# A change to a kernel

A Trainium2 kernel in raw Bass. Each change is traced through the code before it is run; then its result is given, and at the end why.

## The inputs

From the reference program:

~~~python
kernel_name = 'mk_seq_preln_d1_jaxref_r8_4bca52'
_drawn_inputs = setup_inputs
def setup_inputs(seed: int=0):
    np.random.seed(seed)
    _w = jnp.asarray
    def _L0_attn_setup():
        import jax, jax.numpy as jnp
        import numpy as np
        ROPE_BASE = 10000.0
        def _rope_tables(T, head_dim, dtype):
            inv_freq = 1.0 / ROPE_BASE ** (jnp.arange(0, head_dim, 2, dtype=jnp.float32) / head_dim)
            freqs = jnp.arange(T, dtype=jnp.float32)[:, None] * inv_freq[None, :]
            freqs = jnp.repeat(freqs, 2, axis=-1)
            return (jnp.cos(freqs).astype(dtype), jnp.sin(freqs).astype(dtype))
        def _rotate_half(x):
            x = x.reshape(x.shape[:-1] + (-1, 2))
            x1, x2 = (x[..., 0], x[..., 1])
            return jnp.stack((-x2, x1), axis=-1).reshape(x.shape[:-2] + (-1,))
        def _apply_rope(x, cos, sin):
            return x * cos[None, None] + _rotate_half(x) * sin[None, None]
        key = jax.random.key(seed)
        k1, k2, k3 = jax.random.split(key, 3)
        B, T, C = (4, 256, 128)
        x = jax.random.normal(k1, (B, T, C), dtype=jnp.float32)
        W_attn = jax.random.normal(k2, (C, 3 * C), dtype=jnp.float32) * 0.02
        W_proj = jax.random.normal(k3, (C, C), dtype=jnp.float32) * 0.02
        return {'x': x, 'W_attn': W_attn, 'W_proj': W_proj}
    _L0_attn_in = _L0_attn_setup()
    def _L0_ffn_setup():
        import jax, jax.numpy as jnp
        import numpy as np
        from jax.scipy.special import logsumexp
        EPS = 1e-06
        SINKHORN_ITERS = 8
        TEMPERATURE = 1.0
        def sinkhorn(logits):
            t = jnp.log(jnp.clip(logits, EPS)) / TEMPERATURE
            for _ in range(SINKHORN_ITERS):
                t = t - logsumexp(t, axis=-2, keepdims=True)
                t = t - logsumexp(t, axis=-1, keepdims=True)
            return jnp.exp(t)
        key = jax.random.key(seed)
        k1, k2, k3 = jax.random.split(key, 3)
        b, n, d, e, h = (4, 512, 128, 8, 1)
        x = jax.random.normal(k1, (b, n, d), dtype=jnp.float32)
        gate_w = jax.random.normal(k2, (h, d, e), dtype=jnp.float32)
        experts = jax.random.normal(k3, (e, d, d), dtype=jnp.float32) * 0.02
        return {'x': x, 'gate_w': gate_w, 'experts': experts}
    _L0_ffn_in = _L0_ffn_setup()
    _d = {'L0_attn_x': _L0_attn_in['x'], 'L0_attn_W_attn': _L0_attn_in['W_attn'], 'L0_attn_W_proj': _L0_attn_in['W_proj'], 'L0_ffn_gate_w': _L0_ffn_in['gate_w'], 'L0_ffn_experts': _L0_ffn_in['experts']}
    _x0 = _d['L0_attn_x']
    _d['L0_attn_x'] = jax.random.normal(jax.random.fold_in(jax.random.key(seed), 1), (8, 512, 128), dtype=_x0.dtype)
    del _x0
    return _d
def setup_inputs(seed=0):
    import zlib
    import numpy as np
    out = dict(_drawn_inputs(seed))
    spreads = {}
    factors = {'L0_attn_W_attn': 5.65, 'L0_attn_W_proj': 3.685}
    for name, (base, spread) in spreads.items():
        noise = np.random.default_rng([zlib.crc32(name.encode()), seed]).standard_normal(out[name].shape)
        drawn = base * np.exp(spread * noise) if base else spread * noise
        out[name] = jnp.asarray(drawn.astype(out[name].dtype))
    for name, factor in factors.items():
        out[name] = (out[name] * factor).astype(out[name].dtype)
    return out
~~~

## The kernel

This version passes the check below.

~~~python
import numpy as np
import concourse.bass as bass
from concourse import mybir
from contextlib import ExitStack
F32 = mybir.dt.float32
BF16 = mybir.dt.bfloat16
U32 = mybir.dt.uint32
ACT = mybir.ActivationFunctionType
ALU = mybir.AluOpType
AX = mybir.AxisListType
B, T, C = 8, 512, 128
H, HD = 16, 8
E = 8
P = 128
TB = T // P
PAIRS = H // 2
TOPK = T // E
SINKHORN_ITERS = 8
LN_EPS = 1e-5
CLIP_EPS = 1e-6
Q_PART = [0, 0, 0, 1, 1, 2]
K_PART = [0, 1, 2, 0, 1, 0]
HEAD_ROWS = len(Q_PART) * HD
ROWS_K = 2 * HEAD_ROWS
MAX_ROW = ROWS_K
ALL_K = MAX_ROW + 4
VS = HD + 1
VKB = H * VS + 32
STEP = [("u", 0), ("x", 0), ("n", 0), ("u", 1), ("v", 0), ("n", 1), ("u", 2), ("mx", 0), ("v", 1),
        ("u", 3), ("c", 0), ("v", 3), ("u", 4), ("c", 1), ("c", 2), ("v", 2), ("u", 5), ("c", 3), ("c", 4),
        ("x", 1), ("u", 6), ("c", 5), ("ot", 0), ("u", 7), ("c", 6), ("x", 2), ("u", 8), ("c", 7),
        ("c", 8), ("u", 9), ("x", 3), ("c", 9)]
LAST_V = [i for kind, i in STEP if kind == "v"][-1]
EXTRAS = {(0, 1): "xnT n", (0, 2): "q n", (0, 3): "qs n", (1, 0): "yT p", (1, 1): "k n",
          (1, 2): "ks n", (1, 3): "v n", (2, 1): "proj p", (3, 2): "xn2T p", (3, 3): "logits p"}
ROTATE = {(1, "u", 0): 0, (1, "c", 9): 1}
CUT = {(1, "v", 1): (0, 0), (1, "c", 3): (0, 1), (1, "c", 7): (0, 2),
       (2, "u", 1): (1, 0), (2, "v", 3): (1, 1), (2, "c", 3): (1, 2)}
SUBTRACT = {(1, "c", 0): (0, 0), (1, "c", 4): (0, 1), (2, "u", 2): (1, 0), (2, "c", 0): (1, 1)}
NORMALIZE = (0, "u", 3)
STATISTICS2, RSTD2_AT, NORMALIZE2 = (2, "u", 7), (3, "u", 0), (3, "u", 5)
UNITS = [[(3, i, 0)] for i in range(4)] + [[(2, i, 0), (0, i, 3 * P)] for i in range(4)] + \
        [[(1, 2 * i, 0), (1, 2 * i + 1, 2 * P)] for i in range(2)]
NU = len(UNITS)
CHUNKS = [[(i, 0, 0)] for i in range(4)] + [[(i, 1, 0), (i, 3, 3 * P)] for i in range(4)] + \
         [[(2 * i, 2, 0), (2 * i + 1, 2, 2 * P)] for i in range(2)]
NC = len(CHUNKS)
AT = {(i, kb): (c, col) for c, parts in enumerate(CHUNKS) for i, kb, col in parts}
BANK = [0, 1, 2, 0, 1, 2, 0, 1, 2, 1]
BACK = [4, 2, 4, 3, 3, 3, 3, 3, 3, 2]
NZ = 8
ZEROED = {0: 2, 1: 6, 3: 6, 2: 8}
def _shared_bank_order():
    order = []
    for s in range(4):
        for kind, i in STEP:
            if kind == "x" and (s, i) in EXTRAS:
                order.append(EXTRAS[s, i])
            elif kind == "mx":
                order.append(f"mx{s}")
            elif kind == "ot":
                order.append(f"ot{s - 1}" if s > 0 else "ot3 p")
    return order
MISC = _shared_bank_order()
MISC_START = ["xnT n", "q n", "qs n", "k n", "ks n", "v n"]
MISC_END = ["ot3 p", "yT p", "proj p", "xn2T p", "logits p"]
PREV = sum(m.endswith("p") for m in MISC)
NEXT = sum(m.endswith("n") for m in MISC)
class Batch:
    def __init__(self, b, par, prev=True, nxt=True, order=MISC):
        self.b, self.par, self.prev, self.nxt = b, par, prev, nxt
        self.order = [m.split()[0] for m in order
                      if (prev or not m.endswith("p")) and (nxt or not m.endswith("n"))]
        if order is MISC_START:
            self.base = 0
        elif order is MISC_END:
            self.base = b * len(MISC) + len(MISC_START) - PREV - NEXT
        elif not prev:
            self.base = len(MISC_START)
        else:
            self.base = b * len(MISC) + (len(MISC_START) - PREV)
    def extra(self, s, x):
        name, _, kind = EXTRAS.get((s, x), "").partition(" ")
        return name if (kind == "n" and self.nxt) or (kind == "p" and self.prev) else None
    def misc(self, name):
        return self.base + self.order.index(name)
def build(nc, x_in, w_qkv, w_swap, w_proj, gate_w, experts, rope, tri, ident, small, out):
    ctx = ExitStack()
    with ctx:
        def sb(name, shape, dt=F32):
            return ctx.enter_context(nc.sbuf_tensor(name, shape, dt))
        def sem(name):
            return ctx.enter_context(nc.semaphore(name))
        WQKV = sb("WQKV", [P, 3 * C])
        WSWAP = sb("WSWAP", [P, 2 * C])
        WPROJ = sb("WPROJ", [P, C])
        WGATE = sb("WGATE", [P, E])
        WEXP = sb("WEXP", [P, E, C])
        ROPE = sb("ROPE", [P, 4, T])
        TRI = sb("TRI", [P, T])
        IDF = sb("IDF", [P, P])
        IDB = sb("IDB", [P, P], BF16)
        SMALL = sb("SMALL", [P, T + 2 + E])
        RANKC = sb("RANKC", [P, 2], BF16)
        ONES = sb("ONES", [P, P])
        NHALF = sb("NHALF", [P, B * TB])
        ONER = sb("ONER", [2, PAIRS * T], BF16)
        X = sb("X", [P, B * TB, C])
        LG = sb("LG", [P, B * TB, E])
        QP = [sb(f"QP{i}", [P, PAIRS, T], BF16) for i in range(2)]
        KZ = [[sb(f"KZ{i}{h}", [P, PAIRS, T], BF16) for h in range(2)] for i in range(2)]
        VP = [sb(f"VP{i}", [P, TB * VKB]) for i in range(2)]
        PT = [sb(f"PT{i}", [P, NC, T]) for i in range(2)]
        XN = sb("XN", [P, TB, C])
        XNT = sb("XNT", [P, T])
        ST = sb("ST", [P, B * TB, 6])
        MV = sb("MV", [P, B * TB, 2])
        RSTD = sb("RSTD", [P, B * TB])
        TC = sb("TC", [P, T])
        TS = sb("TS", [P, T])
        RES = [sb(f"RES{w}", [P, T]) for w in range(2)]
        PARTS = [sb(f"PARTS{w}", [P, 3, T], BF16) for w in range(2)]
        MX = [sb(f"MX{i}", [P, 16]) for i in range(2)]
        NMX = sb("NMX", [P, 8, 2, 2], BF16)
        JUNK = [sb(f"JUNK{i}", [P, T], BF16) for i in range(3)]
        OT = sb("OT", [P, T])
        RSUM = sb("RSUM", [P, TB, 4])
        Y = sb("Y", [P, TB, C])
        YT = sb("YT", [P, T])
        XN2 = sb("XN2", [P, TB, C])
        ST2 = sb("ST2", [P, TB, 6])
        MV2 = sb("MV2", [P, TB, 2])
        RSTD2 = sb("RSTD2", [P, TB])
        XN2S = sb("XN2S", [P, T])
        KT = sb("KT", [P, B, TB, E])
        PROD = sb("PROD", [P, TB, B, E])
        SCALED = sb("SCALED", [P, B, TB, E])
        RINV = sb("RINV", [P, B * TB])
        RSC = sb("RSC", [P, B * TB])
        CSC = sb("CSC", [P, B, E])
        GT = sb("GT", [B * E, T])
        TOPV = sb("TOPV", [B * E, 8])
        TOPI8 = sb("TOPI8", [B * E, 8], U32)
        TOPF = sb("TOPF", [B * E, 2, TOPK])
        IT = sb("IT", [P, B * E // 2])
        OH = [sb(f"OH{i}", [P, T], BF16) for i in range(2)]
        KEY = sb("KEY", [P, B * TB, E])
        KMAX = sb("KMAX", [P, B * TB])
        HARD = sb("HARD", [P, B * TB, E])
        W = sb("W", [P, B * TB * E])
        XS = [sb(f"XS{i}", [P, T]) for i in range(2)]
        PA = [sb(f"PA{i}", [P, 4, C]) for i in range(2)]
        SS = [sb(f"SS{i}", [P, 4, C]) for i in range(2)]
        S2 = [sb(f"S2{i}", [P, 2, C]) for i in range(2)]
        O1 = [sb(f"O1{i}", [P, C]) for i in range(2)]
        OUTB = [sb(f"OUTB{i}", [P, TB, C]) for i in range(2)]
        CHB = ctx.enter_context(nc.psum_tensor("CHB", [P, 3 * T], F32))
        ROWB = ctx.enter_context(nc.psum_tensor("ROWB", [P, 3 * T], F32))
        CH = [CHB[:, T * i:T * i + T] for i in range(3)]
        ROWP = [ROWB[:, T * i:T * i + T] for i in range(3)]
        EXPB = [CHB[:, 0:2 * T], ROWB[:, 0:2 * T]]
        PVB = ctx.enter_context(nc.psum_tensor("PVB", [P, T], F32))
        MB = ctx.enter_context(nc.psum_tensor("MB", [P, T], F32))
        MBH = MB[:, :].bitcast(BF16)
        MB4 = MB[:, :].rearrange("p (a c) -> p a c", a=TB)
        xn2_dram = nc.dram_tensor("xn2_scratch", [B, P, T], F32, kind="Internal").ap()
        scratch = nc.dram_tensor("parts_scratch", [2, 2, 2, 3, HD, PAIRS, T], BF16, kind="Internal").ap()
        ident_loaded = sem("ident_loaded")
        x_first = sem("x_first_loaded")
        x_rest = sem("x_rest_loaded")
        weights = sem("weights_loaded")
        built = sem("constants_built")
        one_rows = sem("one_rows_loaded")
        rows_ready = sem("score_rows_ready")
        row_max = sem("row_max_done")
        nmax_high = sem("minus_max_high")
        nmax_ready = sem("minus_max_ready")
        chunk_ready = sem("score_chunk_ready")
        exp_done = sem("exp_done")
        causal_done = sem("causal_done")
        pv_done = sem("pv_done")
        pv_copied = sem("pv_copied")
        misc_full = sem("misc_full")
        misc_free = sem("misc_free")
        ln_stats = sem("ln_stats")
        ln_rstd = sem("ln_rstd")
        xn_ready = sem("xn_ready")
        ln2_stats = sem("ln2_stats")
        ln2_rstd = sem("ln2_rstd")
        xn2_ready = sem("xn2_ready")
        resid = [sem("q_residual"), sem("k_residual")]
        part = [sem("q_part"), sem("k_part")]
        xn2_saved = sem("xn2_saved")
        stored = [sem("q_stored"), sem("k_stored")]
        loaded = [sem("q_loaded"), sem("k_loaded")]
        sink_prod = sem("sinkhorn_product")
        sink_sum = sem("sinkhorn_sum")
        gt_ready = sem("gates_transposed")
        topi_ready = sem("top_indices")
        it_ready = sem("indices_transposed")
        onehot = sem("onehot_ready")
        onehot_used = sem("onehot_used")
        w_ready = sem("weights_of_experts")
        xs_ready = [sem("xn2_even_loaded"), sem("xn2_odd_loaded")]
        y_full = sem("expert_outputs")
        pa_ready = sem("upper_experts_weighted")
        lower = sem("lower_experts_added")
        tile_out = sem("tile_out")
        out_saved = [sem("out_even_saved"), sem("out_odd_saved")]
        block = ctx.enter_context(nc.Block())
        def batches(eng, one):
            one(Batch(0, 0, prev=False))
            with eng.Fori(1, B - 2, 2) as i:
                one(Batch(i, 1))
                one(Batch(i + 1, 0))
            one(Batch(B - 1, 1, nxt=False))
        @block.sync
        def _(sp):
            xv = x_in.rearrange("b (t p) c -> b p t c", p=P)
            Xv = [X[:, TB * b:TB * b + TB, :] for b in range(B)]
            sp.dma_start(Xv[0], xv[0]).then_inc(x_first, 16)
            sp.dma_start(IDF[:, :], ident).then_inc(ident_loaded, 16)
            sp.dma_start(WQKV[:, :], w_qkv).then_inc(weights, 16)
            sp.dma_start(WSWAP[:, :], w_swap).then_inc(weights, 16)
            sp.dma_start(ROPE[:, :, :], rope).then_inc(weights, 16)
            sp.dma_start(TRI[:, :], tri).then_inc(weights, 16)
            sp.dma_start(WPROJ[:, :], w_proj).then_inc(weights, 16)
            sp.dma_start(WGATE[:, :], gate_w).then_inc(weights, 16)
            sp.dma_start(SMALL[:, :], small).then_inc(weights, 16)
            for b in range(1, B):
                sp.dma_start(Xv[b], xv[b]).then_inc(x_rest, 16)
            sp.dma_start(WEXP[:, :, :], experts.rearrange("e d o -> d e o")).then_inc(weights, 16)
            sp.wait_ge(built, 8)
            for i in range(2):
                for h in range(2):
                    r = MAX_ROW + 2 * h
                    sp.dma_start(KZ[i][h][r:r + 2, :, :].rearrange("p a t -> p (a t)"),
                                 ONER[:, :]).then_inc(one_rows, 16)
            def trip(b, par, w, used):
                sp.wait_ge(part[w], 3 * b + 3)
                if used:
                    sp.wait_ge(chunk_ready, 4 * NC * (b - 1))
                sc = scratch[w, par]
                for h in range(2):
                    sp.dma_start(sc[h].rearrange("n d a t -> (d a) n t"),
                                 PARTS[w][64 * h:64 * h + 64, :, :]).then_inc(stored[w], 16)
                sp.wait_ge(stored[w], 32 * b + 32)
                for h in range(2):
                    rows = (QP[par] if w == 0 else KZ[par][h])[:, :, :].rearrange("p a t -> p (a t)")
                    for i, n in ((0, 3), (1, 2), (2, 1)):
                        slot = Q_PART.index(i)
                        r = HEAD_ROWS * h + HD * slot
                        if w == 0:
                            src = sc[h, i].rearrange("d a t -> d (a t)")
                            src = bass.AP(tensor=src.tensor, offset=src.offset,
                                          ap=[[0, n]] + [list(x) for x in src.ap])
                        else:
                            src = sc[h, 0:n].rearrange("n d a t -> (n d) (a t)")
                        sp.dma_start(rows[r:r + HD * n, :], src).then_inc(loaded[w], 16)
            trip(0, 0, 0, False)
            trip(0, 0, 1, False)
            def one(bt):
                if bt.nxt:
                    trip(bt.b + 1, 1 - bt.par, 0, bt.prev)
                    trip(bt.b + 1, 1 - bt.par, 1, bt.prev)
                if bt.prev:
                    save_xn2(bt)
            def save_xn2(bt):
                sp.wait_ge(misc_free, bt.misc("xn2T") + 1)
                sp.dma_start(xn2_dram[bass.ds(bt.b - 1, 1), :, :].rearrange("a p t -> p (a t)"),
                             XN2S[:, :]).then_inc(xn2_saved, 16)
            batches(sp, one)
            save_xn2(Batch(B, 0, order=MISC_END))
            sp.wait_ge(xn2_saved, 16 * B)
            def load_xn2(b, par):
                sp.dma_start(XS[par][:, :], xn2_dram[bass.ds(b, 1), :, :].rearrange("a p t -> p (a t)")
                             ).then_inc(xs_ready[par], 16)
            def store(b, par):
                sp.wait_ge(tile_out, 4 * b + 4)
                sp.dma_start(out[bass.ds(b, 1), :, :].rearrange("b (t p) c -> p (b t) c", p=P),
                             OUTB[par][:, :, :]).then_inc(out_saved[par], 16)
            load_xn2(0, 0)
            load_xn2(1, 1)
            with sp.Fori(0, B - 3, 2) as i:
                for par in range(2):
                    store(i + par, par)
                    load_xn2(i + 2 + par, par)
            store(B - 2, 0)
            store(B - 1, 1)
            sp.wait_ge(out_saved[0], 8 * B)
            sp.wait_ge(out_saved[1], 8 * B)
        @block.tensor
        def _(pe):
            def misc(bt, name):
                n = bt.misc(name)
                if not isinstance(n, int) or n > 0:
                    pe.wait_ge(misc_free, n)
            def score_rows(b, par, s, u):
                n = 4 * NU * b + NU * s + u
                if s == 0 and u == 0:
                    pe.wait_ge(loaded[0], 96 * b + 96)
                    pe.wait_ge(loaded[1], 96 * b + 96)
                if not isinstance(b, int) or n >= BACK[u]:
                    pe.wait_ge(row_max, n + 1 - BACK[u])
                for qb, i, col in UNITS[u]:
                    pair, keys = 2 * s + i // 2, P * (qb + 1)
                    last = pe.matmul(ROWP[BANK[u]][:, col:col + keys], QP[par][0:ROWS_K, pair, P * qb:keys],
                                     KZ[par][i % 2][0:ROWS_K, pair, 0:keys], start=True, stop=True)
                last.then_inc(rows_ready, 1)
            def chunk(b, par, s, c, bt):
                n = 4 * NC * b + NC * s + c
                if c == 0:
                    pe.wait_ge(misc_free, bt.misc(f"mx{s}") + 1)
                if not isinstance(b, int) or n >= BACK[c]:
                    pe.wait_ge(exp_done, n + 1 - BACK[c])
                for i, kb, col in CHUNKS[c]:
                    pair, n = 2 * s + i // 2, T - P * kb
                    last = pe.matmul(CH[BANK[c]][:, col:col + n], KZ[par][i % 2][0:ALL_K, pair, P * kb:P * kb + P],
                                     QP[par][0:ALL_K, pair, P * kb:T], start=True, stop=True)
                last.then_inc(chunk_ready, 1)
            def values(b, par, s, kb):
                pe.wait_ge(causal_done, NZ * (4 * b + s) + ZEROED[kb])
                if kb == 0 and not (isinstance(b, int) and 4 * b + s == 0):
                    pe.wait_ge(pv_copied, 4 * b + s)
                for i in range(4):
                    c, col = AT[i, kb]
                    v = VKB * kb + VS * (4 * s + i)
                    last = pe.matmul(PVB[32 * i:32 * i + 32, P * kb:T], VP[par][:, v:v + 32],
                                     PT[s % 2][:, c, col:col + T - P * kb],
                                     start=(kb == 0), stop=(kb == LAST_V))
                if kb == LAST_V:
                    last.then_inc(pv_done, 1)
            def transposes(src):
                for t in range(TB):
                    last = pe.transpose(MB[:, P * t:P * t + P], src(t), IDF[:, :])
                return last
            def out_transposed(bt, b, s, name):
                misc(bt, name)
                pe.wait_ge(pv_copied, 4 * b + s + 1)
                transposes(lambda t: OT[:, P * t:P * t + P]).then_inc(misc_full, 1)
            def max_rows(bt, b, s):
                misc(bt, f"mx{s}")
                pe.wait_ge(nmax_ready, 4 * b + s + 1)
                for j in range(2):
                    for qb in range(TB):
                        col = T * j + P * qb
                        last = pe.transpose(MBH[MAX_ROW:MAX_ROW + 4, col:col + P],
                                            NMX[:, 2 * qb + j, :, :].rearrange("p h n -> p (h n)"), IDB[:, :])
                last.then_inc(misc_full, 1)
            def xn_transposed(bt):
                misc(bt, "xnT")
                pe.wait_ge(xn_ready, bt.b + 2)
                transposes(lambda t: XN[:, t, :]).then_inc(misc_full, 1)
            def project(bt, name, weight):
                misc(bt, name)
                pe.matmul(MB[:, :], weight, XNT[:, :], start=True, stop=True).then_inc(misc_full, 1)
            def q(bt): project(bt, "q", WQKV[:, 0:C])
            def qs(bt): project(bt, "qs", WSWAP[:, 0:C])
            def k(bt): project(bt, "k", WQKV[:, C:2 * C])
            def ks(bt): project(bt, "ks", WSWAP[:, C:2 * C])
            def by_tiles(bt, name, src, weight, n):
                misc(bt, name)
                for t in range(TB):
                    last = pe.matmul(MB[:, n * t:n * t + n], src[:, P * t:P * t + P], weight,
                                     start=True, stop=True)
                last.then_inc(misc_full, 1)
            def v(bt): by_tiles(bt, "v", XNT, WQKV[:, 2 * C:3 * C], C)
            def y_transposed(bt):
                misc(bt, "yT")
                transposes(lambda t: Y[:, t, :]).then_inc(misc_full, 1)
            def proj(bt): by_tiles(bt, "proj", YT, WPROJ[:, :], C)
            def xn2_transposed(bt):
                misc(bt, "xn2T")
                pe.wait_ge(xn2_ready, bt.b)
                transposes(lambda t: XN2[:, t, :]).then_inc(misc_full, 1)
            def logits(bt): by_tiles(bt, "logits", XN2S, WGATE[:, :], E)
            extras = {"xnT": xn_transposed, "q": q, "qs": qs, "k": k, "ks": ks, "v": v,
                      "yT": y_transposed, "proj": proj, "xn2T": xn2_transposed, "logits": logits}
            pe.wait_ge(ident_loaded, 16)
            pe.wait_ge(built, 8)
            start = Batch(-1, 1, order=MISC_START)
            xn_transposed(start)
            pe.wait_ge(weights, 128)
            for op in (q, qs, k, ks, v):
                op(start)
            for u in range(NU):
                score_rows(0, 0, 0, u)
            pe.wait_ge(one_rows, 64)
            def one(bt):
                b, par = bt.b, bt.par
                for s in range(4):
                    nb, npar, ns = (b, par, s + 1) if s < 3 else (b + 1, 1 - par, 0)
                    vb, vpar, vs = (b, par, s - 1) if s > 0 else (b - 1, 1 - par, 3)
                    has_next, has_values = s < 3 or bt.nxt, s > 0 or bt.prev
                    for kind, i in STEP:
                        if kind == "u" and has_next:
                            score_rows(nb, npar, ns, i)
                        elif kind == "mx":
                            max_rows(bt, b, s)
                        elif kind == "c":
                            chunk(b, par, s, i, bt)
                        elif kind == "v" and has_values:
                            values(vb, vpar, vs, i)
                        elif kind == "ot" and has_values:
                            out_transposed(bt, vb, vs, f"ot{vs}")
                        elif kind == "x" and bt.extra(s, i):
                            extras[bt.extra(s, i)](bt)
            batches(pe, one)
            end = Batch(B, 0, order=MISC_END)
            for kind, i in STEP:
                if kind == "v":
                    values(B - 1, 1, 3, i)
            out_transposed(end, B - 1, 3, "ot3")
            y_transposed(end)
            proj(end)
            xn2_transposed(end)
            logits(end)
            with pe.Fori(0, SINKHORN_ITERS) as i:
                pe.wait_ge(sink_prod, i + 1)
                for t in range(TB):
                    last = pe.matmul(MB[:, 0:B * E], ONES[:, :], PROD[:, t, :, :].rearrange("p b e -> p (b e)"),
                                     start=(t == 0), stop=(t == TB - 1))
                last.then_inc(sink_sum, 1)
            pe.wait_ge(sink_prod, SINKHORN_ITERS + 1)
            for t in range(TB):
                last = pe.transpose(PVB[0:B * E, P * t:P * t + P], PROD[:, t, :, :].rearrange("p b e -> p (b e)"), IDF[:, :])
            last.then_inc(gt_ready, 1)
            pe.wait_ge(topi_ready, 1)
            pe.transpose(MB[:, 0:B * E], TOPF[:, :, :].rearrange("p a j -> p (a j)"),
                         IDF[0:B * E, 0:B * E]).then_inc(it_ready, 1)
            pe.sem_inc(onehot_used, 2)
            with pe.Fori(0, B) as b:
                for e2 in range(E // 2):
                    pe.wait_ge(onehot, 4 * b + e2 + 1)
                    for t in range(TB):
                        last = pe.matmul(ROWB[:, bass.ds(32 * b + (2 * T + 8 * t + 2 * e2), 2)],
                                         OH[e2 % 2][:, P * t:P * t + P], RANKC[:, :], start=True, stop=True)
                    last.then_inc(onehot_used, 1)
            def tiles(b, par):
                pe.wait_ge(xs_ready[par], 8 * (b - par) + 16)
                for t in range(TB):
                    if not isinstance(b, int) or b > 0 or t >= 2:
                        pe.wait_ge(pa_ready, 4 * b + t - 1)
                        pe.wait_ge(lower, 4 * b + t - 1)
                    for half in range(2):
                        last = pe.matmul(EXPB[t % 2][:, T * half:T * half + T], XS[par][:, P * t:P * t + P],
                                         WEXP[:, 4 * half:4 * half + 4, :].rearrange("p e o -> p (e o)"),
                                         start=True, stop=True)
                    last.then_inc(y_full, 1)
            tiles(0, 0)
            tiles(1, 1)
            with pe.Fori(2, B - 1, 2) as i:
                tiles(i, 0)
                tiles(i + 1, 1)
        @block.scalar
        def _(act):
            def take(bt, name, dst, src):
                act.wait_ge(misc_full, bt.misc(name) + 1)
                act.activation(dst, src, ACT.Copy).then_inc(misc_free, 1)
            def xn_taken(bt): take(bt, "xnT", XNT[:, :], MB[:, :])
            def v_taken(bt):
                dst = VP[1 - bt.par][:, :].rearrange("p (t v) -> p t v", t=TB)[:, :, 0:H * VS]
                for t in range(TB):
                    if t == 0:
                        act.wait_ge(misc_full, bt.misc("v") + 1)
                    last = act.activation(dst[:, t].rearrange("p (h d) -> p h d", d=VS)[:, :, 0:HD],
                                          MB4[:, t].rearrange("p (h d) -> p h d", d=HD), ACT.Copy)
                last.then_inc(misc_free, 1)
            def y_taken(bt): take(bt, "yT", YT[:, :], MB[:, :])
            def xn2_taken(bt):
                if not isinstance(bt.b, int) or bt.b > 1:
                    act.wait_ge(xn2_saved, 16 * bt.b - 16)
                take(bt, "xn2T", XN2S[:, :], MB[:, :])
            def cut(b, w, i):
                act.wait_ge(resid[w], 3 * b + i + 1)
                if i == 0 and not (isinstance(b, int) and b == 0):
                    act.wait_ge(stored[w], 32 * b)
                act.activation(PARTS[w][:, i, :], RES[w][:, :], ACT.Copy).then_inc(part[w], 1)
            def exps(b, s, c):
                act.wait_ge(chunk_ready, 4 * NC * b + NC * s + c + 1)
                if c == 0 and not (isinstance(b, int) and 4 * b + s < 2):
                    act.wait_ge(pv_done, 4 * b + s - 1)
                act.activation(PT[s % 2][:, c, :], CH[BANK[c]], ACT.Exp).then_inc(exp_done, 1)
            def max_rows_taken(bt, par, s):
                take(bt, f"mx{s}", QP[par][MAX_ROW:MAX_ROW + 4, 2 * s:2 * s + 2, :].rearrange("p a t -> p (a t)"),
                     MBH[MAX_ROW:MAX_ROW + 4, :])
            def values_taken(b, s):
                act.wait_ge(pv_done, 4 * b + s + 1)
                act.activation(OT[:, :], PVB[:, :], ACT.Copy).then_inc(pv_copied, 1)
            extras = {"xnT": xn_taken, "v": v_taken, "yT": y_taken, "xn2T": xn2_taken}
            start = Batch(-1, 1, order=MISC_START)
            xn_taken(start)
            for w in range(2):
                for i in range(3):
                    cut(0, w, i)
            act.wait_ge(built, 8)
            v_taken(start)
            def one(bt):
                for s in range(4):
                    vb, vs = (bt.b, s - 1) if s > 0 else (bt.b - 1, 3)
                    for kind, i in STEP:
                        if kind == "c":
                            exps(bt.b, s, i)
                        elif kind == "mx":
                            max_rows_taken(bt, bt.par, s)
                        elif (kind, i) == ("v", LAST_V) and (s > 0 or bt.prev):
                            values_taken(vb, vs)
                        elif kind == "x" and bt.extra(s, i) in extras:
                            extras[bt.extra(s, i)](bt)
                        if bt.nxt and (s, kind, i) in CUT:
                            cut(bt.b + 1, *CUT[s, kind, i])
            batches(act, one)
            end = Batch(B, 0, order=MISC_END)
            values_taken(B - 1, 3)
            y_taken(end)
            xn2_taken(end)
            act.wait_ge(w_ready, 1)
            def weigh(b):
                for t in range(TB):
                    act.wait_ge(y_full, 4 * b + t + 1)
                    if not isinstance(b, int) or b > 0 or t >= 2:
                        act.wait_ge(lower, 4 * b + t - 1)
                    for e in range(4):
                        last = act.activation(PA[t % 2][:, e, :], EXPB[t % 2][:, T + C * e:T + C * e + C], ACT.Copy,
                                              scale=W[:, bass.ds(32 * b + (8 * t + 4 + e), 1)])
                    last.then_inc(pa_ready, 1)
            weigh(0)
            with act.Fori(1, B) as b:
                weigh(b)
        @block.gpsimd
        def _(pool):
            pool.memset(NHALF[:, :], -0.5)
            pool.memset(ONES[:, :], 1.0).then_inc(built, 1)
            pool.memset(ONER[:, :], 1.0).then_inc(built, 1)
            for i in range(2):
                pool.memset(KZ[i][1][:, :, :].rearrange("p a t -> p (a t)").bitcast(U32), 0).then_inc(built, 1)
            def rstd(n, stats, mv, dst, done):
                pool.wait_ge(stats, n)
                pool.nop(nofuse=True)
                pool.tensor_scalar(dst, mv[:, :, 1], LN_EPS, None, ALU.add)
                pool.drain()
                pool.tensor_tensor(dst, dst, NHALF[:, 0:dst.shape[1]], ALU.pow).then_inc(done, 1)
            def rotate(bt, w):
                b = bt.b + 1
                pool.wait_ge(misc_free, bt.misc(("qs", "ks")[w]) + 1)
                if not (isinstance(b, int) and b == 0):
                    pool.wait_ge(part[w], 3 * b)
                pool.tensor_tensor(RES[w][:, :], TC[:, :], TS[:, :], ALU.add).then_inc(resid[w], 1)
            def subtract(b, w, i):
                pool.wait_ge(part[w], 3 * b + i + 1)
                pool.tensor_tensor(RES[w][:, :], RES[w][:, :], PARTS[w][:, i, :], ALU.subtract).then_inc(resid[w], 1)
            def causal(b, s, z):
                c = z + 2 if z >= 2 else 2 * z + 1
                pool.wait_ge(exp_done, 4 * NC * b + NC * s + c + 1)
                pool.nop(nofuse=True)
                if z < 2:
                    v = PT[s % 2][:, c - 1:c + 1, 0:P]
                else:
                    cols = [col // P for _, _, col in CHUNKS[c]]
                    v = PT[s % 2][:, c, :].rearrange("p (a t) -> p a t", a=TB)[:, 0:TB:cols[1] - cols[0], :]
                pool.affine_select(out=v, in_=v, pattern=[[0, 2], [1, P]], compare_op=ALU.is_ge, fill=0.0,
                                   base=0, channel_multiplier=-1).then_inc(causal_done, 1)
            rstd(1, ln_stats, MV[:, 0:TB], RSTD[:, 0:TB], ln_rstd)
            start = Batch(-1, 1, order=MISC_START)
            for w in range(2):
                rotate(start, w)
                subtract(0, w, 0)
                subtract(0, w, 1)
            rstd(2, ln_stats, MV[:, TB:], RSTD[:, TB:], ln_rstd)
            def one(bt):
                for s in range(4):
                    for kind, i in STEP:
                        if kind == "c" and (i >= 4 or i % 2 == 1):
                            causal(bt.b, s, i - 2 if i >= 4 else i // 2)
                        if bt.nxt and (s, kind, i) in ROTATE:
                            rotate(bt, ROTATE[s, kind, i])
                        if bt.nxt and (s, kind, i) in SUBTRACT:
                            subtract(bt.b + 1, *SUBTRACT[s, kind, i])
                        if bt.prev and (s, kind, i) == RSTD2_AT:
                            rstd(bt.b, ln2_stats, MV2, RSTD2[:, :], ln2_rstd)
            batches(pool, one)
            rstd(B, ln2_stats, MV2, RSTD2[:, :], ln2_rstd)
            def finish(b, par):
                if not isinstance(b, int) or b >= 2:
                    pool.wait_ge(out_saved[par], 8 * (b - par))
                for t in range(TB):
                    pool.wait_ge(lower, 4 * b + t + 1)
                    pool.tensor_tensor(O1[t % 2][:, :], S2[t % 2][:, 0, :], S2[t % 2][:, 1, :], ALU.add)
                    pool.drain()
                    pool.tensor_tensor(OUTB[par][:, t, :], O1[t % 2][:, :],
                                       X[:, bass.ds(4 * b + t, 1), :].rearrange("p a c -> p (a c)"),
                                       ALU.add).then_inc(tile_out, 1)
            finish(0, 0)
            finish(1, 1)
            with pool.Fori(2, B - 1, 2) as i:
                finish(i, 0)
                finish(i + 1, 1)
        @block.vector
        def _(dve):
            dve.memset(KZ[0][0][:, :, :].rearrange("p a t -> p (a t)").bitcast(U32), 0).then_inc(built, 1)
            dve.memset(KZ[1][0][:, :, :].rearrange("p a t -> p (a t)").bitcast(U32), 0).then_inc(built, 1)
            def tile_of(b, t):
                return X[:, bass.ds(4 * b + t, 1), :].rearrange("p a c -> p (a c)")
            def statistics(tiles, st, mv, done):
                for t, x in enumerate(tiles):
                    dve.bn_stats(out=st[:, t, :], in_=x)
                dve.drain()
                for t in range(len(tiles)):
                    last = dve.bn_aggr(out=mv[:, t, :], in_=st[:, t, :])
                last.then_inc(done, 1)
            def normalize(b, mean, rs, dst, done):
                for t in range(TB):
                    last = dve.tensor_scalar(dst[:, t, :], tile_of(b, t), mean(t), rs(t), ALU.subtract, ALU.mult)
                last.then_inc(done, 1)
            def normalize_x(b):
                normalize(b, lambda t: MV[:, bass.ds(TB * b + t, 1), 0],
                          lambda t: RSTD[:, bass.ds(TB * b + t, 1)], XN, xn_ready)
            def normalize_x2(b):
                dve.wait_ge(ln2_rstd, b + 1)
                normalize(b, lambda t: MV2[:, t, 0:1], lambda t: RSTD2[:, t:t + 1], XN2, xn2_ready)
            def turn(bt, name, i, w, dst):
                b = bt.b + 1
                if i % 2 == 0:
                    if w == 1:
                        dve.wait_ge(resid[0], 3 * b + 1)
                    elif not (isinstance(b, int) and b == 0):
                        dve.wait_ge(resid[1], 3 * b - 2)
                dve.wait_ge(misc_full, bt.misc(name) + 1)
                dve.tensor_tensor(dst[:, :], MB[:, :], ROPE[:, i, :], ALU.mult).then_inc(misc_free, 1)
            def row_maxima(b, s, u):
                dve.wait_ge(rows_ready, 4 * NU * b + NU * s + u + 1)
                dve.nop(nofuse=True)
                for qb, i, col in UNITS[u]:
                    n = P * (qb + 1)
                    last = dve.tensor_tensor_reduce(out=JUNK[BANK[u]][:, col:col + n], in0=ROWP[BANK[u]][:, col:col + n],
                                                    in1=TRI[:, T - n:T], scale=1.0, scalar=-3e38,
                                                    op0=ALU.add, op1=ALU.max,
                                                    accum_out=MX[s % 2][:, 4 * qb + i:4 * qb + i + 1])
                last.then_inc(row_max, 1)
            def minus_max(b, s, half):
                mx = MX[s % 2][:, :].rearrange("p (a h) -> p a h", h=2)
                if half == 0:
                    dve.wait_ge(row_max, NU * (4 * b + s + 1))
                    dve.tensor_scalar(NMX[:, :, :, 0], mx, -1.0, None, ALU.mult).then_inc(nmax_high, 1)
                else:
                    dve.wait_ge(nmax_high, 4 * b + s + 1)
                    dve.scalar_tensor_tensor(out=NMX[:, :, :, 1], in0=mx, scalar=-1.0, in1=NMX[:, :, :, 0],
                                             op0=ALU.mult, op1=ALU.subtract).then_inc(nmax_ready, 1)
            def out_taken(bt, s):
                o = MB[:, :].rearrange("p (t i r) -> p t i r", t=TB, i=4)
                y = Y[:, :, 32 * s:32 * s + 32].rearrange("p t (i d) -> p t i d", i=4)
                dve.wait_ge(misc_full, bt.misc(f"ot{s}") + 1)
                dve.reciprocal(RSUM[:, :, :], o[:, :, :, HD])
                dve.drain()
                dve.tensor_tensor(y, o[:, :, :, 0:HD], RSUM[:, :, :].unsqueeze(3).to_broadcast([P, TB, 4, HD]),
                                  ALU.mult).then_inc(misc_free, 1)
            def add_attention(bt):
                dve.wait_ge(misc_full, bt.misc("proj") + 1)
                xt = X[:, bass.ds(4 * (bt.b - 1), TB), :].rearrange("p t c -> p (t c)")
                dve.tensor_tensor(xt, MB[:, :], xt, ALU.add).then_inc(misc_free, 1)
            def statistics2(b):
                statistics([tile_of(b, t) for t in range(TB)], ST2, MV2, ln2_stats)
            def clip_logits(bt):
                dve.wait_ge(misc_full, bt.misc("logits") + 1)
                dve.tensor_scalar(LG[:, bass.ds(4 * (bt.b - 1), TB), :].rearrange("p t e -> p (t e)"),
                                  MB[:, 0:TB * E], CLIP_EPS, None, ALU.max).then_inc(misc_free, 1)
            extras = {"q": lambda bt: turn(bt, "q", 0, 0, TC), "qs": lambda bt: turn(bt, "qs", 1, 0, TS),
                      "k": lambda bt: turn(bt, "k", 2, 1, TC), "ks": lambda bt: turn(bt, "ks", 3, 1, TS),
                      "proj": add_attention, "logits": clip_logits}
            dve.wait_ge(x_first, 16)
            statistics([X[:, t, :] for t in range(TB)], ST[:, 0:TB], MV[:, 0:TB], ln_stats)
            dve.wait_ge(ln_rstd, 1)
            normalize(0, lambda t: MV[:, t, 0:1], lambda t: RSTD[:, t:t + 1], XN, xn_ready)
            for i in range(2):
                dve.memset(VP[i][:, :], 1.0).then_inc(built, 1)
            dve.wait_ge(ident_loaded, 16)
            dve.wait_ge(weights, 128)
            dve.tensor_copy(IDB[:, :], IDF[:, :])
            dve.tensor_copy(RANKC[:, :], SMALL[:, T:T + 2])
            dve.drain()
            start = Batch(-1, 1, order=MISC_START)
            turn(start, "q", 0, 0, TC)
            turn(start, "qs", 1, 0, TS)
            turn(start, "k", 2, 1, TC)
            turn(start, "ks", 3, 1, TS)
            dve.wait_ge(x_rest, 16 * (B - 1))
            statistics([X[:, t, :] for t in range(TB, B * TB)], ST[:, TB:], MV[:, TB:], ln_stats)
            for u in range(NU):
                row_maxima(0, 0, u)
            dve.wait_ge(ln_rstd, 2)
            def one(bt):
                b, par = bt.b, bt.par
                for s in range(4):
                    nb, npar, ns = (b, par, s + 1) if s < 3 else (b + 1, 1 - par, 0)
                    has_next, has_values = s < 3 or bt.nxt, s > 0 or bt.prev
                    for kind, i in STEP:
                        if kind == "u" and has_next:
                            row_maxima(nb, ns, i)
                        elif kind == "n":
                            minus_max(b, s, i)
                        elif kind == "ot" and has_values:
                            out_taken(bt, (s - 1) % 4)
                        elif kind == "x" and bt.extra(s, i) in extras:
                            extras[bt.extra(s, i)](bt)
                        if bt.nxt and (s, kind, i) == NORMALIZE:
                            normalize_x(b + 1)
                        if bt.prev and (s, kind, i) == STATISTICS2:
                            statistics2(b - 1)
                        if bt.prev and (s, kind, i) == NORMALIZE2:
                            normalize_x2(b - 1)
            batches(dve, one)
            end = Batch(B, 0, order=MISC_END)
            out_taken(end, 3)
            add_attention(end)
            dve.drain()
            statistics2(B - 1)
            normalize_x2(B - 1)
            clip_logits(end)
            dve.drain()
            def per_token(v):
                return v[:, :].rearrange("p (b t) -> p b t", b=B).unsqueeze(3).to_broadcast([P, B, TB, E])
            prod4 = PROD[:, :, :, :].rearrange("p t b e -> p b t e")
            lg4 = LG[:, :, :].rearrange("p (b t) e -> p b t e", b=B)
            dve.tensor_reduce(out=RSC[:, :], in_=LG[:, :, :], axis=AX.X, op=ALU.max)
            dve.drain()
            dve.reciprocal(RINV[:, :], RSC[:, :])
            dve.drain()
            dve.tensor_tensor(KT[:, :, :, :], lg4, per_token(RINV), ALU.mult)
            dve.drain()
            dve.tensor_tensor(prod4, KT[:, :, :, :], per_token(RSC), ALU.mult).then_inc(sink_prod, 1)
            def rescale(i):
                dve.wait_ge(sink_sum, i + 1)
                dve.reciprocal(CSC[:, :, :].rearrange("p b e -> p (b e)"), MB[:, 0:B * E])
                dve.drain()
                dve.tensor_tensor(SCALED[:, :, :, :], KT[:, :, :, :],
                                  CSC[:, :, :].unsqueeze(2).to_broadcast([P, B, TB, E]), ALU.mult)
                dve.drain()
                dve.tensor_reduce(out=RINV[:, :], in_=SCALED[:, :, :, :].rearrange("p b t e -> p (b t) e"),
                                  axis=AX.X, op=ALU.add)
                dve.drain()
                dve.reciprocal(RSC[:, :], RINV[:, :])
                dve.drain()
            with dve.Fori(0, SINKHORN_ITERS - 1) as i:
                rescale(i)
                dve.tensor_tensor(prod4, KT[:, :, :, :], per_token(RSC), ALU.mult).then_inc(sink_prod, 1)
            rescale(SINKHORN_ITERS - 1)
            dve.tensor_tensor(prod4, SCALED[:, :, :, :], per_token(RSC), ALU.mult).then_inc(sink_prod, 1)
            dve.wait_ge(gt_ready, 1)
            dve.tensor_copy(GT[:, :], PVB[0:B * E, :])
            dve.drain()
            with dve.Fori(0, TOPK - 8, 8) as r:
                dve.max(out=TOPV[:, :], in_=GT[:, :])
                dve.drain()
                dve.max_index(out=TOPI8[:, :], in_max=TOPV[:, :], in_values=GT[:, :])
                dve.match_replace(out=GT[:, :], in_to_replace=TOPV[:, :], in_values=GT[:, :], imm_value=-1.0)
                dve.drain()
                dve.tensor_copy(TOPF[:, 0, bass.ds(r, 8)], TOPI8[:, :])
                dve.tensor_copy(TOPF[:, 1, bass.ds(r, 8)], TOPI8[:, :])
            dve.max(out=TOPV[:, :], in_=GT[:, :])
            dve.drain()
            dve.max_index(out=TOPI8[:, :], in_max=TOPV[:, :], in_values=GT[:, :])
            dve.drain()
            dve.tensor_copy(TOPF[:, 0, TOPK - 8:TOPK], TOPI8[:, :])
            dve.tensor_copy(TOPF[:, 1, TOPK - 8:TOPK], TOPI8[:, :]).then_inc(topi_ready, 1)
            dve.wait_ge(it_ready, 1)
            for half in range(2):
                dve.tensor_copy(IT[64 * half:64 * half + 64, :],
                                MB[64 * half:64 * half + 64, 0:B * E].rearrange("p (c h) -> p c h", h=2)[:, :, half])
            dve.drain()
            with dve.Fori(0, B) as b:
                for e2 in range(E // 2):
                    dve.wait_ge(onehot_used, 4 * b + e2 + 1)
                    dve.tensor_scalar(OH[e2 % 2][:, :], SMALL[:, 0:T], IT[:, bass.ds(4 * b + e2, 1)], None,
                                      ALU.is_equal).then_inc(onehot, 1)
            dve.wait_ge(onehot_used, 2 + 4 * B)
            numbers = SMALL[:, T + 2:T + 2 + E].unsqueeze(1).to_broadcast([P, B * TB, E])
            dve.scalar_tensor_tensor(out=KEY[:, :, :], in0=ROWB[:, 2 * T:2 * T + B * TB * E].rearrange("p (t e) -> p t e", e=E),
                                     scalar=float(E), in1=numbers, op0=ALU.mult, op1=ALU.add)
            dve.drain()
            dve.tensor_reduce(out=KMAX[:, :], in_=KEY[:, :, :], axis=AX.X, op=ALU.max)
            dve.drain()
            dve.tensor_tensor(HARD[:, :, :], KEY[:, :, :], KMAX[:, :].unsqueeze(2).to_broadcast([P, B * TB, E]),
                              ALU.is_equal)
            dve.drain()
            dve.scalar_tensor_tensor(out=HARD[:, :, :], in0=KEY[:, :, :], scalar=float(E), in1=HARD[:, :, :],
                                     op0=ALU.is_ge, op1=ALU.mult)
            dve.drain()
            dve.tensor_scalar(SCALED[:, :, :, :], prod4, 0.5, None, ALU.is_gt)
            dve.drain()
            dve.tensor_tensor(W[:, :], HARD[:, :, :].rearrange("p t e -> p (t e)"),
                              SCALED[:, :, :, :].rearrange("p b t e -> p (b t e)"), ALU.mult).then_inc(w_ready, 1)
            dve.drain()
            def add_lower(b):
                for t in range(TB):
                    dve.wait_ge(y_full, 4 * b + t + 1)
                    dve.wait_ge(pa_ready, 4 * b + t + 1)
                    for e in range(4):
                        dve.scalar_tensor_tensor(out=SS[t % 2][:, e, :], in0=EXPB[t % 2][:, C * e:C * e + C],
                                                 scalar=W[:, bass.ds(32 * b + (8 * t + e), 1)],
                                                 in1=PA[t % 2][:, e, :], op0=ALU.mult, op1=ALU.add)
                    dve.drain()
                    if not isinstance(b, int) or b > 0 or t >= 2:
                        dve.wait_ge(tile_out, 4 * b + t - 1)
                    dve.tensor_tensor(S2[t % 2][:, :, :], SS[t % 2][:, 0:2, :], SS[t % 2][:, 2:4, :], ALU.add).then_inc(lower, 1)
            add_lower(0)
            with dve.Fori(1, B) as b:
                add_lower(b)
_OUT = (B, T, C)
def _layout():
    half, d, pair = np.meshgrid(np.arange(2), np.arange(HD), np.arange(PAIRS), indexing="ij")
    cols = ((2 * pair + half) * HD + d).reshape(-1)
    swap = ((2 * pair + half) * HD + (d ^ 1)).reshape(-1)
    inv = (np.float32(1.0) / np.float32(10000.0) ** (np.arange(0, HD, 2, dtype=np.float32) / np.float32(HD)))
    freqs = np.arange(T, dtype=np.float32)[:, None] * inv.astype(np.float32)[None, :]
    cos, sin = np.cos(freqs).astype(np.float32), np.sin(freqs).astype(np.float32)
    dd = d.reshape(-1)
    c = cos[:, dd // 2].T
    s = sin[:, dd // 2].T * np.where(dd % 2 == 0, -1.0, 1.0)[:, None].astype(np.float32)
    scale = np.float32(1.0) / np.sqrt(np.float32(HD))
    rope = np.stack([c * scale, s * scale, c, s], axis=1).astype(np.float32)
    tri = np.zeros((P, T), np.float32)
    q, k = np.meshgrid(np.arange(P), np.arange(P), indexing="ij")
    tri[:, T - P:] = np.where(k > q, np.float32(-3e38), np.float32(0))
    small = np.zeros((P, T + 2 + E), np.float32)
    small[:, 0:T] = np.arange(T)
    place = np.arange(P) % TOPK + 1
    small[:, T] = np.where(np.arange(P) < TOPK, place, 0)
    small[:, T + 1] = np.where(np.arange(P) >= TOPK, place, 0)
    small[:, T + 2:] = np.arange(E)
    return cols, swap, rope, tri, small
def kernel(L0_attn_x, L0_attn_W_attn, L0_attn_W_proj, L0_ffn_gate_w, L0_ffn_experts):
    import concourse.bacc as _bacc
    from concourse.bass_utils import run_bass_kernel_spmd as _run
    cols, swap, rope, tri, small = _layout()
    w = np.asarray(L0_attn_W_attn)
    arrays = {
        "x": np.ascontiguousarray(L0_attn_x),
        "w_qkv": np.ascontiguousarray(np.concatenate([w[:, cols], w[:, C + cols], w[:, 2 * C:]], axis=1)),
        "w_swap": np.ascontiguousarray(np.concatenate([w[:, swap], w[:, C + swap]], axis=1)),
        "w_proj": np.ascontiguousarray(L0_attn_W_proj),
        "gate_w": np.ascontiguousarray(np.asarray(L0_ffn_gate_w)[0]),
        "experts": np.ascontiguousarray(L0_ffn_experts),
        "rope": rope, "tri": tri, "ident": np.eye(P, dtype=np.float32), "small": small,
    }
    nc = _bacc.Bacc("TRN2", target_bir_lowering=False, num_devices=1)
    args = [nc.dram_tensor(f"in_{name}", a.shape, mybir.dt.from_np(a.dtype), kind="ExternalInput").ap()
            for name, a in arrays.items()]
    out = nc.dram_tensor("out_0", _OUT, F32, kind="ExternalOutput").ap()
    build(nc, *args, out)
    r = _run(nc, [{f"in_{name}": a for name, a in arrays.items()}], core_ids=[0])
    return r.results[0]["out_0"]
~~~

## The check

Each version is built for the chip and then run in the instruction-level simulator with its race detector on. The run must end, and the outputs must be finite and agree with the reference within bounds. A version can fail by a data race, a semaphore race, a deadlock, NaN or inf, wrong values, a read of memory that it has not written, or a refusal by the build. The simulator fills memory that was never written with NaN and refuses most reads of bytes that still belong to an earlier tile.

## Change 1, to the kernel above

~~~diff
--- before.py
+++ after.py
@@ -26,19 +26,19 @@
 ALL_K = MAX_ROW + 4
 VS = HD + 1
 VKB = H * VS + 32
-STEP = [("u", 0), ("x", 0), ("n", 0), ("u", 1), ("v", 0), ("n", 1), ("u", 2), ("mx", 0), ("v", 1),
-        ("u", 3), ("c", 0), ("v", 3), ("u", 4), ("c", 1), ("c", 2), ("v", 2), ("u", 5), ("c", 3), ("c", 4),
+STEP = [("u", 0), ("n", 0), ("u", 1), ("v", 0), ("x", 0), ("n", 1), ("u", 2), ("v", 1), ("mx", 0),
+        ("u", 3), ("v", 3), ("c", 0), ("u", 4), ("c", 1), ("c", 2), ("v", 2), ("u", 5), ("c", 3), ("c", 4),
         ("x", 1), ("u", 6), ("c", 5), ("ot", 0), ("u", 7), ("c", 6), ("x", 2), ("u", 8), ("c", 7),
         ("c", 8), ("u", 9), ("x", 3), ("c", 9)]
 LAST_V = [i for kind, i in STEP if kind == "v"][-1]
-EXTRAS = {(0, 1): "xnT n", (0, 2): "q n", (0, 3): "qs n", (1, 0): "yT p", (1, 1): "k n",
-          (1, 2): "ks n", (1, 3): "v n", (2, 1): "proj p", (3, 2): "xn2T p", (3, 3): "logits p"}
-ROTATE = {(1, "u", 0): 0, (1, "c", 9): 1}
-CUT = {(1, "v", 1): (0, 0), (1, "c", 3): (0, 1), (1, "c", 7): (0, 2),
-       (2, "u", 1): (1, 0), (2, "v", 3): (1, 1), (2, "c", 3): (1, 2)}
-SUBTRACT = {(1, "c", 0): (0, 0), (1, "c", 4): (0, 1), (2, "u", 2): (1, 0), (2, "c", 0): (1, 1)}
-NORMALIZE = (0, "u", 3)
-STATISTICS2, RSTD2_AT, NORMALIZE2 = (2, "u", 7), (3, "u", 0), (3, "u", 5)
+EXTRAS = {(0, 0): "xnT n", (0, 1): "q n", (0, 2): "qs n", (0, 3): "k n", (1, 0): "ks n", (1, 1): "yT p",
+          (1, 2): "v n", (1, 3): "proj p", (2, 3): "xn2T p", (3, 1): "logits p"}
+ROTATE = {(0, "c", 8): 0, (1, "c", 2): 1}
+CUT = {(1, "u", 0): (0, 0), (1, "mx", 0): (0, 1), (1, "c", 3): (0, 2),
+       (1, "c", 5): (1, 0), (1, "c", 9): (1, 1), (2, "mx", 0): (1, 2)}
+SUBTRACT = {(1, "u", 1): (0, 0), (1, "v", 3): (0, 1), (1, "c", 5): (1, 0), (2, "u", 0): (1, 1)}
+NORMALIZE = (0, "u", 0)
+STATISTICS2, RSTD2_AT, NORMALIZE2 = (2, "u", 1), (2, "c", 0), (2, "u", 7)
 UNITS = [[(3, i, 0)] for i in range(4)] + [[(2, i, 0), (0, i, 3 * P)] for i in range(4)] + \
         [[(1, 2 * i, 0), (1, 2 * i + 1, 2 * P)] for i in range(2)]
 NU = len(UNITS)
~~~

### Trace

1. Hunk by hunk.
- `STEP`: `("x", 0)` moves behind `("v", 0)`, `("mx", 0)` behind `("v", 1)`, and `("v", 3)` ahead of `("c", 0)`. This touches `MB`, `PVB`, and `misc_full`/`misc_free`.
- `EXTRAS`: new slots for all ten shared-bank jobs. `k` and `ks` come earlier, `proj` goes to (1,3), `xn2T` to (2,3), `logits` to (3,1).
- `ROTATE`, `CUT`, `SUBTRACT`: earlier places for `TC`, `TS`, `RES`, `PARTS`, with semaphores `resid` and `part`.
- `NORMALIZE`: (0,u0), touching `XN`.
- `STATISTICS2`, `RSTD2_AT`, `NORMALIZE2`: (2,u1), (2,c0), (2,u7), touching `X`, `ST2`, `MV2`, `RSTD2`, `XN2`.

2. Do the shared-bank counts still agree? The generated order is xnT, mx0, q, ot3, qs, k | ks, mx1, yT, ot0, v, proj | mx2, ot1, xn2T | mx3, logits, ot2. That is 18 entries with PREV 5 and NEXT 6. The first batch has base 6 and 13 entries, ending at 19. Batch 1 has base 18+6-5 = 19. Batch 7 has base 127 and 12 entries, ending at 139. `MISC_END` has base 144+6-11 = 139. The counts meet, and all engines use the same order.

3. Does moving the `v` steps break accumulation? Their order is still v0, v1, v3, v2, so `LAST_V` is 2 and kb 0 still starts. `ZEROED` 2, 6, 6, 8 refers to the previous group's clears, which Pool issues in the previous s. `values_taken` stays before c3. This closes.

4. Can `xnT` be reached? DVE runs `normalize_x` after u0 and raises `xn_ready`. PE needs b+2 at position 4. The `XN` overwrite follows `misc_full` waits of jobs PE ran after the old transposes. `ln_rstd` was awaited at 2 before the loop. Closed.

5. Are `TC` and `TS` protected? The q and qs turns are at (0,x1) and (0,x2). Pool rotates at (0,c8) after waiting on `misc_free` of qs. The k turn at (0,x3) waits for `resid[0]` at 3b+1, raised by that rotate. Besides the `misc_free` of qs, rotate needs exp c8, earlier clears and the `part` count of the earlier cuts, not the k turn, so there is no cycle. ks at (1,x0) overwrites `TS` after the k turn's wait. The rotate of K at (1,c2) waits for ks's `misc_free`. The next batch's q waits for `resid[1]` at 3b-2. Closed.

6. The residual chain for w=0: cut 0 at ACT (1,u0), subtract at Pool (1,u1), cut 1 at (1,mx), subtract at (1,v3), cut 2 at (1,c3). For w=1: rotate (1,c2), cut (1,c5), subtract (1,c5), cut (1,c9), subtract (2,u0), cut (2,mx). Each subtract waits on `part` and each cut on `resid`. Pool's clear of c5 needs exp c5, which ACT issues before its cut. No cycle. `loaded` follows before (3,u0).

7. `Y` and `VP`: yT at (1,x1) comes after ot3 in s=0 and before ot0. DVE writes ot0 only after `misc_full` for ot0, which PE raises behind yT; the Trainium skill's TensorE page says matmuls complete in program order. `VP[1 - bt.par]` is rewritten at (1,x2), after `values_taken(b-1, 3)` in s=0 saw `pv_done`. Closed.

8. `xn2T`, `logits`: `normalize_x2` at (2,u7) precedes xn2T at (2,x3), which waits for `xn2_ready`. ACT's `xn2_saved` wait concerns the previous batch's save, which SP issues before this batch's trips. `logits` waits for xn2T's `misc_free`. Closed.

9. `rstd` at (2,c0) waits for `ln2_stats`, raised by DVE at (2,u1). DVE reaches it without Pool work beyond s=1. `normalize_x2` waits for `ln2_rstd`. `MV2` and `X` reads there are ordered by that chain. No deadlock.

10. What orders `add_attention` with `statistics2`? The first writes `X` on DVE: `dve.tensor_tensor(xt, MB[:, :], xt, ALU.add).then_inc(misc_free, 1)`. The second reads the same tiles on DVE: `dve.bn_stats(out=st[:, t, :], in_=x)`. In the passing order they sat at (2,x1) and (2,u7), with `out_taken` at (2,ot) between, and that contains `dve.drain()`. Now the write is at (1,x3) and the read follows (2,u1).

11. The DVE instructions between, for b=1: `row_maxima(1,3,0)`, `minus_max(1,2,0)`, `row_maxima(1,3,1)`. None drains; the `dve.nop(nofuse=True)` is not a drain. Does a wait imply the add? `minus_max` waits `row_max` at 10·(4+2+1) = 70, met by u9 at (1,29), issued before the add. For rows (3,u0), number 70, PE waited `row_max` at 70+1-4 = 67. For (3,u1), number 71, it waited 71+1-2 = 70. Neither count includes anything behind the add. PE's first wait on proj's `misc_free` is mx2 at position 8, after u1. The wait on `nmax_high` in n1 also comes after u1. So no semaphore path reaches the `bn_stats`.

12. Could DVE queue order alone close it? The Trainium skill's VectorE page says the pipeline flush is not a data-visibility fence and a same-engine read after write without a wait can be stale, though one intervening op removed it in measurement. Silicon would thus probably return right numbers here. The detector's rule is not printed. The kernel, however, guards even separated pairs: n0 waits on `row_max`, n1 waits on `nmax_high` with u1 between, and the ending puts `dve.drain()` between `add_attention(end)` and `statistics2`. The moved pair is the one place without such a guard.

13. Weighing: counts, cycles and the other buffers close. The remaining fault is the unordered write and read of `X` on DVE, in every batch from 1 on; the forecast is a data race there. Some chance of a pass remains if the detector accepts in-order work with instructions between.

Verdict before the run: it fails with a data race (chance of passing: 30 in 100).

### Result

The version failed with a data race.

~~~text
RaceCondition: Single-core race (core 0)
READ(X) without proper synchronization with prior op WRITE(X) which is DVE instruction #341, but this READ is only synchronized with DVE instructions through #340.
Prior Instruction I-4785 : DVE TensorTensor out=[dt.float32@X_set:R[DVE_tmp_4794][[4096, 128], [1, 512]]] in=[dt.float32@MB_set:[[512, 128], [1, 512]], dt.float32@X_set:R[DVE_tmp_4794][[4096, 128], [1, 512]]] op=AluOpType.add  update:S[misc_free]++1
Current Instruction I-4812 : DVE BNStats out=[dt.float32@ST2_set:[[24, 128], [1, 6]]] in=[dt.float32@X_set:R[DVE_tmp_4794][[4096, 128], [1, 128]]] 
~~~

## Trying a fix

Steps 10 to 12 found this fault. The prior I-4785, DVE #341, is the `add_attention` write of `X`; the current I-4812 is the `bn_stats` reading it, synchronized only through #340. The moved `STATISTICS2` needs a completion point directly before its read.

~~~diff
--- before.py
+++ after.py
@@ -706,4 +706,5 @@
                             normalize_x(b + 1)
                         if bt.prev and (s, kind, i) == STATISTICS2:
+                            dve.drain()
                             statistics2(b - 1)
                         if bt.prev and (s, kind, i) == NORMALIZE2:
~~~

The drain finishes the `X` add before `statistics2` reads, as the ending already does after `add_attention(end)`. It changes no semaphore count and waits only for earlier DVE work, so it adds no cycle. The rotations, cuts, `Y`, `VP` and `MV2` remain ordered by their semaphores. The remaining risk is another race in the moved schedule that this first report hid. Chance of passing: 90 in 100.

The patched version passed the check.

The run confirms that a drain before `statistics2` satisfies the check with all of change 1 kept; the patched version was not run on a chip. For the check the drain cures the fault, since the add is then complete before the read. On a chip it mends no wrong result, since by the code and the pages none is expected there; it answers the check. The completion point need not stand directly before the read, as the try put it: a drain at the end of `add_attention` would be another place; no run tested it.

## Why change 1 failed

The deciding rule comes from the message: in the check a DVE read needs synchronization with DVE's own earlier write. Before the change, `out_taken` also waited on `misc_full` for ot1, which PE raises only after the add's `misc_free`. The Trainium skill's VectorE page reports stale reads between two consecutive DVE ops with no semaphore between them, and one intervening DVE op removed them in measurement; three intervene here.

On a chip. Only the checker objects to this; by the code and the pages no harm to the result on a chip follows (not run).

The trace in hindsight. The forecast was right, and for the right cause. Step 11 decided it; its 70, 67 and 70 recount correctly, and step 10 names the exact pair. Step 12 left open whether the detector accepts in-order DVE work with instructions between; the result settles that it does not. The patched version passed, so the check found no second fault behind this one.

To carry over. When a schedule table moves a DVE write and a later DVE read of the same buffer, check whether a drain, or a wait that is met only after the write's own increment, directly or through another engine, still lies between them; an unrelated step's drain or wait may have been the only protection.
